# A change to a kernel

A Trainium2 kernel in raw Bass. Each change is traced through the code before it is run; then its result is given, and at the end why.

## The inputs

From the reference program:

~~~python
kernel_name = 'mk_xattn_ffn_d1_seqx_r2_a49de9'
~~~

The reference program's inputs, by name, type and shape:

~~~text
x: float32 [2, 2048, 512]
ctx_768: float32 [2, 77, 384]
L0_xattn_Wq: float32 [512, 512]
L0_xattn_Wk: float32 [384, 512]
L0_xattn_Wv: float32 [384, 512]
L0_xattn_Wo: float32 [512, 512]
L0_xattn_bo: float32 [512]
L0_ffn_gate_w: float32 [8, 512]
L0_ffn_w1: float32 [8, 512, 2048]
L0_ffn_w2: float32 [8, 2048, 512]
~~~

## The kernel

This version passes the check below. Parts that the changes do not touch are left out, as marked.

~~~python
import concourse.bass as bass
from concourse import mybir
from concourse.alu_op_type import AluOpType as ALU
from contextlib import ExitStack
F32 = mybir.dt.float32
F32R = mybir.dt.float32r
BF16 = mybir.dt.bfloat16
U32 = mybir.dt.uint32
ACT = mybir.ActivationFunctionType
AX = mybir.AxisListType
P = 128
B, S, D = 2, 2048, 512
H, HD = 8, 64
J, CK = 77, 384
E, F = 8, 2048
CAP = 2 * S // E
KD, KC, KF = D // P, CK // P, F // P
HJ = H * J
HALF = HJ // 2
MAIN, REST = 6 * J, 2 * J
PAIR = 2 * J
CH = [(c * P, min(P, HJ - c * P)) for c in range(-(-HJ // P))]
NCH = len(CH)
WC = NCH * P
TPB = 2
NT = S // P
NBLK = B * NT // TPB
COLS = B * E
CT = CAP // P
EPS = 1e-5
CAND = 3
ROUNDS = 15
NV = 5
def xattn_expert_choice(nc, x, ctx, wq, wk, wv, wo, bo, gate_w, w1, w2, out):
    xn2_rows = nc.dram_tensor("xn2_rows", (B * S, D), F32, kind="Internal").ap()
# ... lines 36 to 39 left out
    top = ExitStack()
    with top:
        def sb(scope, name, shape, dt=F32):
            return scope.enter_context(nc.sbuf_tensor(name, shape, dt))
        def sem(name):
            return top.enter_context(nc.semaphore(name))
        ident = sb(top, "ident", [P, P])
        ones_bf = sb(top, "ones_bf", [P, P], BF16)
        before_bf = sb(top, "before_bf", [P, P], BF16)
        col_iota = sb(top, "col_iota", [P, P], BF16)
        quarter_iota = sb(top, "quarter_iota", [P, CT], BF16)
        part_iota = sb(top, "part_iota", [P, 1], BF16)
# ... lines 52 to 57 stand in the diff
        tok_idx = sb(top, "tok_idx", [P, COLS, CT], U32)
        tok_gate = sb(top, "tok_gate", [P, COLS, CT])
        XB = sb(top, "XB", [P, 2, TPB, D])
        rows_in = XB[:].rearrange("p b t d -> p (b t) d")
        assert 2 * TPB == CT
        ps = top.enter_context(nc.psum_tensor("ps", [P, 8, 512], F32))
# ... lines 64 to 69 left out
        cnt = sb(top, "cnt", [P, E * CAND], BF16)
# ... lines 71 to 98 left out
        BH = sb(attn, "BH", [P, B, NCH, D], F32R)
        BL = sb(attn, "BL", [P, B, NCH, D], F32R)
# ... lines 101 to 114 left out
        c_const = sem("c_const")
# ... lines 116 to 126 left out
        def fold_bufs(n):
            kind, b, c = folds[n]
            pair = ps[:, 2 * (n % 4):2 * (n % 4) + 2, :]
            if kind == "A":
                src = pair[:, :, 0:HALF]
                hi, lo = (t[:, b, c, :].rearrange("p (h j) -> p h j", h=2) for t in (AH, AL))
            else:
                src = pair[:, 0, :]
                hi, lo = BH[:, b, c, :], BL[:, b, c, :]
            return src, hi, lo
        with nc.Block() as block:
            @block.sync
            def _(sp):
# ... lines 140 to 145 left out
                for t in range(TPB):
                    sp.dma_start(bo_rows[:, t, :], bo.partition_broadcast(P)).then_inc(d_bo, 16)
                sp.wait_ge(d_bo, 16 * TPB)
            @block.gpsimd
            def _(pool):
# ... lines 151 to 155 left out
                pool.wait_ge(c_zero, 2)
                pool.affine_select(out=before_bf[:], in_=before_f[:], compare_op=ALU.is_gt, fill=0.0, base=0,
                                   pattern=[[1, P]], channel_multiplier=-1).then_inc(c_const, 1)
# ... lines 159 to 164 stand in the diff
                          allow_small_or_imprecise_dtypes=True).then_inc(c_const, 1)
                pool.iota(part_iota[:], pattern=[[0, 1]], base=0, channel_multiplier=1,
                          allow_small_or_imprecise_dtypes=True).then_inc(c_const, 1)
                pool.iota(tile_iota[:], pattern=[[NT, B], [0, E], [1, NT]], base=0, channel_multiplier=0,
                          allow_small_or_imprecise_dtypes=True).then_inc(c_const, 1)
            @block.tensor
            def _(pe):
# ... lines 172 to 193 left out
                for t in range(KD):
                    bank = (0, 1, 6, 7)[t]
# ... lines 196 to 218 left out
            def _(act):
                for n in range(len(folds)):
                    act.wait_ge(p_fold, n + 1)
                    src, hi, _ = fold_bufs(n)
                    nc.scalar.activation(hi, src, ACT.Copy).then_inc(e_hi, 1)
            @block.vector
            def _(dve):
# ... lines 226 to 232 left out
                for m, (dst, step, bank) in enumerate(((kx, 0, 2), (vx, PAIR, 4))):
                    dve.wait_ge(p_kv, m + 1)
                    for t in range(KD):
                        for h in range(2):
                            at = step * t + h * J
# ... lines 238 to 246 left out
                for n in range(len(folds)):
                    dve.wait_ge(e_hi, n + 1)
                    src, hi, lo = fold_bufs(n)
                    nc.vector.tensor_tensor(lo, src, hi.bitcast(F32), ALU.subtract).then_inc(e_lo, 1)
        init.close()
        tiles = ExitStack()
        XR = sb(tiles, "XR", [P, 2, TPB, D])
        XN = sb(tiles, "XN", [P, TPB, D])
        xTh = sb(tiles, "xTh", [P, TPB, D], F32R)
        xTl = sb(tiles, "xTl", [P, TPB, D], F32R)
        PR = sb(tiles, "PR", [P, TPB, H, J])
        pTh = sb(tiles, "pTh", [P, TPB, NCH, P], F32R)
        pTl = sb(tiles, "pTl", [P, TPB, NCH, P], F32R)
        X1 = sb(tiles, "X1", [P, 2, TPB, D])
        XN2 = sb(tiles, "XN2", [P, 2, TPB, D])
        xn2T = sb(tiles, "xn2T", [P, TPB, D])
        st1 = sb(tiles, "st1", [P, TPB, 6])
        mv1 = sb(tiles, "mv1", [P, TPB, 2])
        rs1 = sb(tiles, "rs1", [P, TPB])
        ve1 = sb(tiles, "ve1", [P, TPB])
        st2 = sb(tiles, "st2", [P, TPB, 6])
# ... lines 268 to 273 stand in the diff
        gmax = sb(tiles, "gmax", [P, TPB])
        gexp = sb(tiles, "gexp", [P, TPB, E])
        gsub = sb(tiles, "gsub", [P, TPB, E])
        gsum = sb(tiles, "gsum", [P, TPB])
        grec = sb(tiles, "grec", [P, TPB])
        d_x = [sem(f"d_x{i}") for i in range(2)]
# ... lines 280 to 290 stand in the diff
        def steps(eng, body):
            for i in range(FIRST, LOOP[0]):
                body(i, i % 2, i // 2, lambda n: 0 <= n < NBLK)
            with eng.Fori(LOOP[0] // 2, LOOP[1] // 2, 1) as k:
                for u in range(2):
# ... lines 296 to 316 stand in the diff
            if not isinstance(i, int):
                return None
            k = (i - GATED) * SLOTS + slot - (SLOTS - 1)
            return k if 0 <= k < ROUNDS else None
# ... lines 321 to 327 stand in the diff
            ins.then_inc(s_link, 1)
            nc.vector.wait_ge(s_link, chained[0])
        def u32(t):
            return t[:].bitcast(U32)
        def spread(t):
            return t[:].unsqueeze(2).broadcast_to([P, E, NT])
        def each_cand(t):
# ... lines 335 to 341 stand in the diff
            dve.wait_ge(s_kept, n)
            nc.vector.tensor_reduce(best[:], kept[:], AX.X, ALU.max).then_inc(s_best, 1)
            dve.wait_ge(s_best, n)
            nc.vector.tensor_tensor(thr[:], thr[:], best[:], ALU.max).then_inc(s_thr, 1)
        def dve_round(dve, b, k):
            n = b * ROUNDS + k + 1
            if k == 0:
                dve.wait_ge(v_gate, (b + 1) * (NBLK // B))
# ... lines 350 to 364 left out
            nc.vector.tensor_tensor(hit[:], probs[:, b].unsqueeze(2).broadcast_to(shape),
                                    cand[:].unsqueeze(3).broadcast_to(shape), ALU.is_ge).then_inc(s_hit, 1)
            nc.vector.tensor_scalar(u32(bits), u32(bits), 2, None, ALU.logical_shift_right).then_inc(s_bits, 1)
            dve.wait_ge(s_hit, n)
            with nc.allow_low_precision(reason="counts up to 16 are exact in bfloat16"):
                nc.vector.tensor_reduce(cnt[:], hit[:].rearrange("p e m t -> p (e m) t"), AX.X,
# ... lines 371 to 377 stand in the diff
            nc.vector.tensor_tensor(tied[:], probs[:, b], spread(thr), ALU.is_equal)
            link(nc.vector.tensor_tensor(above[:], probs[:, b], spread(thr), ALU.is_gt))
            with nc.allow_low_precision(reason="counts up to 16 are exact in bfloat16"):
                nc.vector.tensor_reduce(cnt[:, 0:E], above[:], AX.X, ALU.add).then_inc(s_mask, 1)
        def pe_before(pe, b, m):
            pe.wait_ge(s_mask, 2 * b + m + 1)
            inside, sums, counts, _ = choice(BANK[b])
            if m == 0:
                nc.tensor.matmul(counts[:, 0:E], ones_bf[:], cnt[:, 0:E], start=True, stop=True)
            flat = (tied, chosen)[m][:].rearrange("p c t -> p (c t)")
            nc.tensor.matmul(inside, before_bf[:], flat, start=True, stop=True)
            nc.tensor.matmul(sums, ones_bf[:], flat, start=True, stop=True).then_inc(s_before, 1)
        def dve_places(dve, b, m):
            dve.wait_ge(s_before, 2 * b + m + 1)
            inside, sums, _, _ = choice(BANK[b])
            link(nc.vector.tensor_tensor_scan(run[:].rearrange("p c t -> p (c t)"),
                                              chain[:].rearrange("p c t -> p (c t)"), sums, 0.0, ALU.mult, ALU.add))
            link(nc.vector.tensor_tensor(run2[:], run[:], sums.rearrange("p (c t) -> p c t", t=NT), ALU.subtract))
            nc.vector.tensor_tensor(place[:], run2[:], inside.rearrange("p (c t) -> p c t", t=NT),
                                    ALU.add).then_inc(s_placed, 1)
            dve.wait_ge(s_placed, 2 * b + m + 1)
        def dve_chosen(dve, b):
            dve.wait_ge(s_before, 2 * b + 1)
            nc.vector.tensor_scalar(room[:], choice(BANK[b])[2][:, 0:E], -1.0, float(CAP), ALU.mult, ALU.add)
            dve_places(dve, b, 0)
            link(nc.vector.tensor_tensor(q1[:], place[:], spread(room), ALU.is_lt))
            link(nc.vector.tensor_tensor(q2[:], q1[:], tied[:], ALU.mult))
            nc.vector.tensor_tensor(chosen[:], q2[:], above[:], ALU.add).then_inc(s_mask, 1)
# ... lines 406 to 423 left out
        def dve_vals(b):
            shape = [P, E * NT, CT]
            def each(t):
                return t.unsqueeze(2).broadcast_to(shape)
            link(nc.vector.tensor_tensor(inq[:].rearrange("p c t q -> p (c t) q"),
                                         each(quarter[:].rearrange("p c t -> p (c t)")),
                                         quarter_iota[:].unsqueeze(1).broadcast_to(shape), ALU.is_equal))
            numbers = [part_iota[:].broadcast_to([P, E * NT]), tile_iota[:, b].rearrange("p e t -> p (e t)"),
                       *(g[:].rearrange("p c t -> p (c t)") for g in gp)]
            for v, number in enumerate(numbers):
                last = nc.vector.tensor_tensor(vals[:, b, :, :, v, :].rearrange("p c t q -> p (c t) q"),
                                               inq[:].rearrange("p c t q -> p (c t) q"), each(number), ALU.mult)
            last.then_inc(s_vals, 1)
# ... lines 437 to 440 left out
        def dve_one_hot(c):
            shape = [P, NT, P]
            nc.vector.tensor_tensor(hot[:], rows_flat[:, bass.ds(c * NT, NT)].unsqueeze(2).broadcast_to(shape),
                                    col_iota[:].unsqueeze(1).broadcast_to(shape), ALU.is_equal).then_inc(h_hot, 1)
        def pe_lookup(pe, c, bank):
            pe.wait_ge(h_hot, c + 1)
            for t in range(NT):
                last = nc.tensor.matmul(choice(bank)[3], hot[:, t, :],
                                        vals_flat[:, bass.ds(c * (NT * NV * CT) + t * NV * CT, NV * CT)],
                                        start=(t == 0), stop=(t == NT - 1))
            last.then_inc(h_used, 1)
        def dve_found(dve, c, bank):
            dve.wait_ge(h_used, c + 1)
            nc.vector.tensor_copy(found[:].rearrange("p v q -> p (v q)"), choice(bank)[3]).then_inc(h_found, 1)
            dve.wait_ge(h_found, c + 1)
            nc.vector.tensor_tensor(fsum[:], found[:, 2, :], found[:, 3, :], ALU.add).then_inc(h_fsum, 1)
            nc.vector.scalar_tensor_tensor(out=flat_idx[:, bass.ds(c * CT, CT)], in0=found[:, 1, :], scalar=float(P),
                                           in1=found[:, 0, :], op0=ALU.mult, op1=ALU.add)
            dve.wait_ge(h_fsum, c + 1)
            nc.vector.tensor_tensor(flat_gate[:, bass.ds(c * CT, CT)], fsum[:], found[:, 4, :],
                                    ALU.add).then_inc(h_idx, 1)
# ... lines 462 to 474 left out
        def sp_weights(sp, i, e, g, wait):
# ... lines 476 to 478 left out
            sp.dma_start(w1_raw[:, g % 2], a).then_inc(f_raw[g % 2], 16)
            sp.dma_start(w2_raw[:, g % 2], b).then_inc(f_raw[g % 2], 16)
        def sp_attention(sp):
            def step(i, u, half, has):
# ... lines 483 to 489 left out
                for kind, n in lanes:
                    if kind == "x":
# ... lines 492 to 498 stand in the diff
                        free = sp.snap(n - 1)
                        if early(i, n, 2):
                            sp.wait_ge(v_x1, free)
                        sp.dma_start(XR[:, 1 - u], src).then_inc(d_xr[1 - u], 16)
                    else:
# ... lines 504 to 510 stand in the diff
            def early(i, n, k):
                return n >= k if isinstance(n, int) else True
            for n in range(2):
                sp.dma_start(XB[:, n], x_blk[n]).then_inc(d_x[n], 16)
# ... lines 515 to 519 left out
            for i in range(NBLK - 4, LAST + 1):
                step(i, i % 2, i // 2, lambda n: 0 <= n < NBLK)
                if i == NBLK - 4:
# ... lines 523 to 547 stand in the diff
            nc.scalar.activation(gexp[:], gsub[:], ACT.Exp).then_inc(a_gexp, 1)
# ... lines 549 to 569 stand in the diff
        def stats(src, st, done):
            for t in range(TPB):
                last = nc.vector.bn_stats(st[:, t, :], src[:, t, :])
            last.then_inc(done, 1)
# ... lines 574 to 584 stand in the diff
            nc.vector.tensor_reduce(gmax[:], scores, AX.X, ALU.max).then_inc(v_gmax, 1)
            dve.wait_ge(v_gmax, n + 1)
            nc.vector.tensor_tensor(gsub[:], scores, gmax[:].unsqueeze(2).broadcast_to([P, TPB, E]),
                                    ALU.subtract).then_inc(v_gsub, 1)
        def dve_gate(dve, n):
            dve.wait_ge(a_gexp, n + 1)
            nc.vector.tensor_reduce(gsum[:], gexp[:], AX.X, ALU.add).then_inc(v_gsum, 1)
            dve.wait_ge(v_gsum, n + 1)
            nc.vector.reciprocal(grec[:], gsum[:]).then_inc(v_grec, 1)
            dve.wait_ge(v_grec, n + 1)
            b, pair = n // (NBLK // B), n % (NBLK // B) if isinstance(n, int) else n & (NBLK // B - 1)
            flat = probs[:].rearrange("p b e t -> p (b e t)")
            for t in range(TPB):
                to = b * (E * NT) + pair * TPB + t
# ... lines 599 to 631 stand in the diff
                elif has(i - 2):
# ... lines 633 to 699 stand in the diff
            for t in range(TPB):
                for dk in range(KD):
                    last = nc.tensor.matmul(scores[:, t, :], xn2T[:, t, dk * P:(dk + 1) * P], gwT[:, dk, :],
                                            start=(dk == 0), stop=(dk == KD - 1))
            last.then_inc(p_g, 1)
        def pe_xn2T(u):
            for t in range(TPB):
                for dk in range(KD):
                    last = nc.tensor.transpose(ps[:, 6 + t, dk * P:(dk + 1) * P],
                                               XN2[:, u, t, dk * P:(dk + 1) * P], ident[:])
            last.then_inc(p_xn2T, 1)
        def pe_attention(pe):
            def three(psum, pairs, **kw):
                n = len(pairs)
                for k, (wh, wl, mh, ml) in enumerate(pairs):
                    nc.tensor.matmul(psum, wh, mh, start=(k == 0), stop=False, **kw)
# ... lines 716 to 744 stand in the diff
                        batch = i // (NBLK // B)
                        base = [batch * KD * HJ + dk * HJ for dk in range(KD)]
                    else:
                        base0 = pe.snap(i // (NBLK // B) * (KD * HJ))
# ... lines 749 to 773 stand in the diff
                        for dk in range(KD):
                            last = nc.tensor.transpose(ps[:, 6 + t, dk * P:(dk + 1) * P],
                                                       XN[:, t, dk * P:(dk + 1) * P], ident[:])
                    last.then_inc(p_xT, 1)
                if has(i - 1):
                    pe.wait_ge(v_pTl, i)
                    if has(i - 2):
                        pe.wait_ge(v_x1, i - 1)
                    n = i - 1
                    if isinstance(n, int):
                        batch = n // (NBLK // B)
                        base = [(batch * NCH + c) * D for c in range(NCH)]
                    else:
                        base0 = pe.snap(n // (NBLK // B) * (NCH * D))
                        base = [base0 + c * D for c in range(NCH)]
                    fh, fl = (m[:].rearrange("p b k n -> p (b k n)") for m in (BH, BL))
                    for t in range(TPB):
                        last = three(ps[:, 4 + t, :],
# ... lines 792 to 807 stand in the diff
        ffn = ExitStack()
        SLOTS1, SLOTS2 = 4, 8
# ... lines 810 to 821 left out
        EB = KD * CAP
# ... lines 823 to 838 left out
        def pool_experts(pool):
            def gather(i, first):
                if not first:
                    passed(pool, f_rows, i * CT * 16)
                pool.wait_ge(h_idx, i + 1)
# ... lines 844 to 850 stand in the diff
                    passed(pool, f_tr, i * KD)
                src = xn2_rows[0:S, :] if first else xn2_rows
                for c in range(CT):
                    pool.indirect_dma_start(out=rows_in[:, c, :], out_offset=None, in_=src,
                                            in_offset=bass.IndirectOffsetOnAxis(ap=gidx[:, c:c + 1], axis=0),
                                            ).then_inc(f_rows, 16)
            def body(i, more):
                if more:
                    gather(i + 1, False)
                pool.tensor_copy(sidx[:], flat_idx[:, bass.ds(i * CT, CT)]).then_inc(f_sidx, 1)
# ... lines 861 to 863 left out
                for c in range(CT):
                    pool.indirect_dma_start(out=out_rows,
                                            out_offset=bass.IndirectOffsetOnAxis(ap=sidx[:, c:c + 1], axis=0),
                                            in_=Y[:, c, :], in_offset=None, compute_op=ALU.add,
                                            ).then_inc(f_scat, 16)
# ... lines 869 to 875 stand in the diff
            columns(pool, body)
        def act_experts(act):
            def weights(i, f, wait1, wait2):
# ... lines 879 to 881 left out
                if wait1 is not None:
                    act.wait_ge(f_up, wait1)
                nc.scalar.activation(w1h[:, f % SLOTS1], w1_raw[:, g % 2, :, j * P:(j + 1) * P],
                                     ACT.Copy).then_inc(f_w1h, 1)
                if wait2 is not None:
                    act.wait_ge(f_down, wait2)
                nc.scalar.activation(w2h[:, f % SLOTS2], w2_raw[:, g % 2, j, :], ACT.Copy).then_inc(f_w2h, 1)
            def token_chunk(i, k, bank):
                act.wait_ge(f_tr, i * KD + k + 1)
                half = (i & 1) * EB
                nc.scalar.activation(flat_eTh[:, bass.ds(half + k * CAP, CAP)], ps[:, bank, :],
                                     ACT.Copy).then_inc(f_eTh, 1)
            def body(i, more):
# ... lines 895 to 913 left out
                for c in range(CT // 2, CT):
                    last = nc.scalar.activation(Y[:, c, :], ps[:, c, :], ACT.Copy,
                                                scale=flat_gate[:, bass.ds(i * CT + c, 1)])
                last.then_inc(f_ya, 1)
# ... lines 918 to 923 stand in the diff
        def dve_experts(dve):
            def weights(f, n):
                g, j = divmod(f, GF)
                dve.wait_ge(f_w1h, n + 1)
                nc.vector.tensor_tensor(w1l[:, f % SLOTS1], w1_raw[:, g % 2, :, j * P:(j + 1) * P],
                                        w1h[:, f % SLOTS1].bitcast(F32), ALU.subtract).then_inc(f_w1l, 1)
                dve.wait_ge(f_w2h, n + 1)
                nc.vector.tensor_tensor(w2l[:, f % SLOTS2], w2_raw[:, g % 2, j, :],
                                        w2h[:, f % SLOTS2].bitcast(F32), ALU.subtract).then_inc(f_w2l, 1)
            def token_chunk(i, k, bank):
                dve.wait_ge(f_eTh, i * KD + k + 1)
                at = bass.ds((i & 1) * EB + k * CAP, CAP)
                nc.vector.tensor_tensor(flat_eTl[:, at], ps[:, bank, :], flat_eTh[:, at].bitcast(F32),
                                        ALU.subtract).then_inc(f_eTl, 1)
            def body(i, more):
# ... lines 939 to 976 left out
                for c in range(CT // 2):
                    last = nc.vector.tensor_scalar(Y[:, c, :], ps[:, c, :], flat_gate[:, bass.ds(i * CT + c, 1)],
                                                   None, ALU.mult)
                last.then_inc(f_yd, 1)
# ... lines 981 to 988 stand in the diff
            columns(dve, body)
        def pe_experts(pe):
            def transposes(i, k, bank):
# ... lines 992 to 1026 left out
            def body(i, more):
                halves[0] = (i & 1) * EB if isinstance(i, int) else pe.snap((i & 1) * EB)
                for f in range(KF):
# ... lines 1030 to 1036 stand in the diff
                        pe.wait_ge(a_xn2T, NBLK)
                        pe_gate(gate_sc7)
                    if q is not None and q - 1 in ROUNDS_AT:
# ... lines 1040 to 1097 left out
~~~

## The check

Each version is built for the chip and then run in the instruction-level simulator with its race detector on. The run must end, and the outputs must be finite and agree with the reference within bounds. A version can fail by a data race, a semaphore race, a deadlock, NaN or inf, wrong values, a read of memory that it has not written, or a refusal by the build. The simulator fills memory that was never written with NaN and refuses most reads of bytes that still belong to an earlier tile.

## Change 1, to the kernel above

~~~diff
--- before.py
+++ after.py
@@ -52,6 +52,7 @@
         tile_iota = sb(top, "tile_iota", [P, B, E, NT], BF16)
         eps_c = sb(top, "eps_c", [P, TPB])
         pow_c = sb(top, "pow_c", [P, TPB])
+        minus_c = sb(top, "minus_c", [P, TPB])
         bo_rows = sb(top, "bo_rows", [P, TPB, D])
         gwT = sb(top, "gwT", [P, KD, E])
         probs = sb(top, "probs", [P, B, E, NT])
@@ -159,6 +160,7 @@
                 pool.memset(ones_bf[:], 1.0).then_inc(c_const, 1)
                 pool.memset(eps_c[:], EPS).then_inc(c_const, 1)
                 pool.memset(pow_c[:], -0.5).then_inc(c_const, 1)
+                pool.memset(minus_c[:], -1.0).then_inc(c_const, 1)
                 pool.iota(col_iota[:], pattern=[[1, P]], base=0, channel_multiplier=0,
                           allow_small_or_imprecise_dtypes=True).then_inc(c_const, 1)
                 pool.iota(quarter_iota[:], pattern=[[1, CT]], base=0, channel_multiplier=0,
@@ -268,6 +270,9 @@
         mv2 = sb(tiles, "mv2", [P, TPB, 2])
         rs2 = sb(tiles, "rs2", [P, TPB])
         ve2 = sb(tiles, "ve2", [P, TPB])
+        nb1 = sb(tiles, "nb1", [P, TPB])
+        nb2 = sb(tiles, "nb2", [P, TPB])
+        nmax = sb(tiles, "nmax", [P, TPB, H])
         smax = sb(tiles, "smax", [P, TPB, H])
         ssum = sb(tiles, "ssum", [P, TPB * H])
         srec = sb(tiles, "srec", [P, TPB * H])
@@ -280,11 +285,11 @@
         d_xr = [sem(f"d_xr{i}") for i in range(2)]
         d_x1 = [sem(f"d_x1{i}") for i in range(2)]
         d_xn2 = [sem(f"d_xn2{i}") for i in range(2)]
-        (v_st1, v_mv1, g_ve1, g_rs1, v_xn, p_xT, a_xTh, v_xTl, p_s, v_max, v_sub, a_exp, v_sum, v_rec, g_prob,
-         p_pT, a_pTh, v_pTl, p_o, g_xr, v_x1, v_st2, v_mv2, g_ve2, g_rs2, v_xn2, p_xn2T, a_xn2T, p_g,
-         v_gmax, v_gsub, a_gexp, v_gsum, v_grec, v_gate) = (sem(n) for n in (
-             "v_st1 v_mv1 g_ve1 g_rs1 v_xn p_xT a_xTh v_xTl p_s v_max v_sub a_exp v_sum v_rec g_prob "
-             "p_pT a_pTh v_pTl p_o g_xr v_x1 v_st2 v_mv2 g_ve2 g_rs2 v_xn2 p_xn2T a_xn2T p_g "
+        (v_st1, v_mv1, g_ve1, g_rs1, g_nb1, a_xn, p_xT, a_xTh, v_xTl, p_s, v_max, v_nmax, a_exp, v_rec, g_prob,
+         p_pT, a_tails, v_tails, a_pTh, v_pTl, p_o, g_xr, v_x1, v_st2, v_mv2, g_ve2, g_rs2, g_nb2, a_xn2, p_xn2T,
+         a_xn2T, p_g, v_gmax, v_gsub, a_gexp, v_gsum, v_grec, v_gate) = (sem(n) for n in (
+             "v_st1 v_mv1 g_ve1 g_rs1 g_nb1 a_xn p_xT a_xTh v_xTl p_s v_max v_nmax a_exp v_rec g_prob "
+             "p_pT a_tails v_tails a_pTh v_pTl p_o g_xr v_x1 v_st2 v_mv2 g_ve2 g_rs2 g_nb2 a_xn2 p_xn2T a_xn2T p_g "
              "v_gmax v_gsub a_gexp v_gsum v_grec v_gate").split())
         FIRST, LAST = -2, NBLK
         LOOP = (4, NBLK // B + 2)
@@ -296,21 +301,19 @@
                     body(2 * k + u, u, k, lambda n: True)
             for i in range(LOOP[1], LAST + 1):
                 body(i, i % 2, i // 2, lambda n: 0 <= n < NBLK)
-        def scores(t, part):
-            return (ps[:, 2 * t, 0:MAIN], ps[:, 1, t * REST:(t + 1) * REST])[part]
-        SCORES = (ps[:, 0:4:2, 0:MAIN].rearrange("p t (h j) -> p t h j", j=J),
-                  ps[:, 1, 0:TPB * REST].rearrange("p (t h j) -> p t h j", t=TPB, j=J))
-        HEADS = ((0, MAIN // J), (MAIN // J, H))
+        def tile_scores(t):
+            return ps[:, 2 * t:2 * t + 2, 0:HALF].rearrange("p s (h j) -> p s h j", j=J)
         TAIL = CH[-1][1]
-        tails = ps[0:TAIL, 3, 0:TPB * P].rearrange("p (t q) -> p t q", q=P)
-        gate_sc, gate_sc7 = (ps[:, bank, 0:TPB * E].rearrange("p (t e) -> p t e", e=E) for bank in (3, 7))
+        tails = ps[0:TAIL, 1:3, HALF:HALF + P]
+        gate_sc = ps[:, 3, HALF:HALF + TPB * E].rearrange("p (t e) -> p t e", e=E)
+        gate_sc7 = ps[:, 7, 0:TPB * E].rearrange("p (t e) -> p t e", e=E)
         (s_init, s_bits, s_cand, s_hit, s_cnt, s_tot, s_kept, s_best, s_thr, s_link, s_mask, s_before, s_placed, s_vals, h_hot,
          h_used, h_found, h_fsum, h_idx) = (sem(n) for n in (
              "s_init s_bits s_cand s_hit s_cnt s_tot s_kept s_best s_thr s_link s_mask s_before s_placed s_vals h_hot "
              "h_used h_found h_fsum h_idx").split())
-        SLOTS = 4
+        SLOTS = 3
         GATED = NBLK // B + 2
-        CHOICE = GATED + (ROUNDS + 1) // SLOTS
+        CHOICE = GATED + ROUNDS // SLOTS
         def at(i, n):
             return isinstance(i, int) and i == n
         def round_at(i, slot):
@@ -321,7 +324,9 @@
         def choice(bank):
             inside, sums = ps[:, bank, 128:128 + E * NT], ps[:, bank, 256:256 + E * NT]
             return inside, sums, ps[:, bank, 384:384 + E * CAND], ps[:, bank, 416:416 + NV * CT]
-        BANK = (3, 7)
+        BANK = (0, 7)
+        def round_bank(b, k):
+            return BANK[1] if b == 1 else 0 if k % SLOTS == 0 else 3
         chained = [0]
         def link(ins):
             chained[0] += 1
@@ -335,7 +340,7 @@
             return t.unsqueeze(2).broadcast_to([P, E, CAND])
         def dve_narrow(dve, b, k):
             n = b * ROUNDS + k + 1
-            counts = choice(BANK[b])[2].rearrange("p (e m) -> p e m", m=CAND)
+            counts = choice(round_bank(b, k))[2].rearrange("p (e m) -> p e m", m=CAND)
             dve.wait_ge(s_tot, n)
             nc.vector.scalar_tensor_tensor(out=kept[:], in0=counts, scalar=float(CAP), in1=cand[:],
                                            op0=ALU.is_ge, op1=ALU.mult).then_inc(s_kept, 1)
@@ -371,7 +376,7 @@
                                         ALU.add).then_inc(s_cnt, 1)
         def pe_round(pe, b, k):
             pe.wait_ge(s_cnt, b * ROUNDS + k + 1)
-            nc.tensor.matmul(choice(BANK[b])[2], ones_bf[:], cnt[:], start=True, stop=True).then_inc(s_tot, 1)
+            nc.tensor.matmul(choice(round_bank(b, k))[2], ones_bf[:], cnt[:], start=True, stop=True).then_inc(s_tot, 1)
         def dve_masks(dve, b):
             dve_narrow(dve, b, ROUNDS - 1)
             dve.wait_ge(s_thr, (b + 1) * ROUNDS)
@@ -492,7 +497,7 @@
                         src = x_blk[n]
                         free = sp.snap(n - 1)
                         if early(i, n, 2):
-                            sp.wait_ge(v_xn, free)
+                            sp.wait_ge(a_xn, free)
                         sp.dma_start(XB[:, u], src).then_inc(d_x[u], 16)
                     elif kind == "xr":
                         src = x_blk[n]
@@ -504,7 +509,7 @@
                         to1, to2, done = out_blk[n], xn2_blk[n], sp.snap(n + 1)
                         sp.wait_ge(v_x1, done)
                         sp.dma_start(to1, X1[:, u]).then_inc(d_x1[u], 16)
-                        sp.wait_ge(v_xn2, done)
+                        sp.wait_ge(a_xn2, done)
                         sp.dma_start(to2, XN2[:, u]).then_inc(d_xn2[u], 16)
             def has_(has, n):
                 return has(n) if isinstance(n, int) else True
@@ -523,25 +528,30 @@
                     for g in range(2):
                         sp_weights(sp, 0, 0, g, False)
             step(LAST + 1, (LAST + 1) % 2, (LAST + 1) // 2, lambda n: 0 <= n < NBLK)
-        def pool_rstd(pool, mv, ve, rs, ready, mid, done, n):
+        def pool_rstd(pool, mv, ve, rs, nb, ready, mid, scaled, done, used, n):
             pool.wait_ge(ready, n + 1)
+            if not isinstance(n, int) or n > 0:
+                pool.wait_ge(used, n)
+            pool.tensor_tensor(nb[:], mv[:, :, 0], minus_c[:], ALU.mult)
             pool.tensor_tensor(ve[:], mv[:, :, 1], eps_c[:], ALU.add).then_inc(mid, 1)
             pool.wait_ge(mid, n + 1)
-            pool.tensor_tensor(rs[:], ve[:], pow_c[:], ALU.pow).then_inc(done, 1)
+            pool.tensor_tensor(rs[:], ve[:], pow_c[:], ALU.pow).then_inc(scaled, 1)
+            pool.wait_ge(scaled, n + 1)
+            pool.tensor_tensor(nb[:], nb[:], rs[:], ALU.mult).then_inc(done, 1)
         def pool_attention(pool):
             def step(i, u, half, has):
                 if has(i - 1):
                     pool.wait_ge(d_xr[1 - u], 16 * half + 16 * u)
                     pool.tensor_tensor(XR[:, 1 - u], XR[:, 1 - u], bo_rows[:], ALU.add).then_inc(g_xr, 1)
                 if has(i - 2):
-                    pool_rstd(pool, mv2, ve2, rs2, v_mv2, g_ve2, g_rs2, i - 2)
+                    pool_rstd(pool, mv2, ve2, rs2, nb2, v_mv2, g_ve2, g_rs2, g_nb2, a_xn2, i - 2)
                 if has(i + 2):
-                    pool_rstd(pool, mv1, ve1, rs1, v_mv1, g_ve1, g_rs1, i + 2)
+                    pool_rstd(pool, mv1, ve1, rs1, nb1, v_mv1, g_ve1, g_rs1, g_nb1, a_xn, i + 2)
                 if has(i):
-                    pool.wait_ge(v_rec, i + 1)
-                    p = PR[:].rearrange("p t h j -> p (t h) j")
-                    pool.tensor_tensor(p, p, srec[:].unsqueeze(2).broadcast_to([P, TPB * H, J]),
-                                       ALU.mult).then_inc(g_prob, 1)
+                    for t in range(TPB):
+                        pool.wait_ge(v_rec, 2 * i + t + 1)
+                        over = srec[:, t * H:(t + 1) * H].unsqueeze(2).broadcast_to([P, H, J])
+                        pool.tensor_tensor(PR[:, t], PR[:, t], over, ALU.mult).then_inc(g_prob, 1)
             steps(pool, step)
         def act_gate_exp(act, n):
             act.wait_ge(v_gsub, n + 1)
@@ -549,21 +559,42 @@
         def act_xn2T(act, n):
             act.wait_ge(p_xn2T, n + 1)
             nc.scalar.activation(xn2T[:], ps[:, 6:8, :], ACT.Copy).then_inc(a_xn2T, 1)
+        def act_normalise(act, src, rs, nb, dst, ready, done, n):
+            act.wait_ge(ready, n + 1)
+            for t in range(TPB):
+                last = nc.scalar.activation(dst[:, t, :], src[:, t, :], ACT.Identity, bias=nb[:, t:t + 1],
+                                            scale=rs[:, t:t + 1])
+            last.then_inc(done, 1)
         def act_attention(act):
+            def exp(i, t):
+                act.wait_ge(v_nmax, 2 * i + t + 1)
+                for h in range(H):
+                    last = nc.scalar.activation(PR[:, t, h, :], tile_scores(t)[:, h // 4, h % 4, :], ACT.Exp,
+                                                bias=nmax[:, t, h:h + 1], scale=HD ** -0.5,
+                                                accum_out=ssum[:, t * H + h:t * H + h + 1])
+                last.then_inc(a_exp, 1)
             def step(i, u, half, has):
                 if has(i - 1):
                     act.wait_ge(p_pT, i)
+                    nc.scalar.activation(pTh[0:TAIL, :, NCH - 1, :], tails, ACT.Copy).then_inc(a_tails, 1)
                     nc.scalar.activation(pTh[:, :, 0:NCH - 1, :],
-                                         ps[:, 6:8, :].rearrange("p t (c q) -> p t c q", q=P), ACT.Copy)
-                    nc.scalar.activation(pTh[0:TAIL, :, NCH - 1, :], tails, ACT.Copy).then_inc(a_pTh, 1)
+                                         ps[:, 6:8, :].rearrange("p t (c q) -> p t c q", q=P),
+                                         ACT.Copy).then_inc(a_pTh, 1)
+                if has(i - 3):
+                    act_gate_exp(act, i - 3)
+                if has(i - 2):
+                    if not isinstance(i, int) or i >= 4:
+                        act.wait_ge(d_xn2[u], 16 * half - 16)
+                    act_normalise(act, X1[:, u], rs2, nb2, XN2[:, u], g_nb2, a_xn2, i - 2)
+                if has(i):
+                    exp(i, 0)
                 if has(i + 1):
                     act.wait_ge(p_xT, i + 2)
                     nc.scalar.activation(xTh[:], ps[:, 6:8, :], ACT.Copy).then_inc(a_xTh, 1)
                 if has(i):
-                    act.wait_ge(v_sub, i + 1)
-                    nc.scalar.activation(PR[:], PR[:], ACT.Exp, scale=HD ** -0.5).then_inc(a_exp, 1)
-                if has(i - 3):
-                    act_gate_exp(act, i - 3)
+                    exp(i, 1)
+                if has(i + 2):
+                    act_normalise(act, XB[:, u], rs1, nb1, XN, g_nb1, a_xn, i + 2)
                 if has(i - 2):
                     act_xn2T(act, i - 2)
             steps(act, step)
@@ -574,11 +605,6 @@
         def aggregate(st, mv, done):
             for t in range(TPB):
                 last = nc.vector.bn_aggr(mv[:, t, :], st[:, t, :])
-            last.then_inc(done, 1)
-        def normalise(src, mv, rs, dst, done):
-            for t in range(TPB):
-                last = nc.vector.tensor_scalar(dst[:, t, :], src[:, t, :], mv[:, t, 0:1], rs[:, t:t + 1],
-                                               ALU.subtract, ALU.mult)
             last.then_inc(done, 1)
         def dve_gate_scores(dve, n, scores):
             dve.wait_ge(p_g, n + 1)
@@ -599,33 +625,44 @@
                 last = nc.vector.tensor_scalar(flat[:, bass.ds(to, E, step=NT)], gexp[:, t, :],
                                                grec[:, t:t + 1], None, ALU.mult)
             last.then_inc(v_gate, 1)
+        def dve_x1(dve, n, u, stored):
+            dve.wait_ge(p_o, n + 1)
+            dve.wait_ge(g_xr, n + 1)
+            if stored is not None:
+                dve.wait_ge(d_x1[u], stored)
+            nc.vector.tensor_tensor(X1[:, u], ps[:, 4:6, :], XR[:, u], ALU.add).then_inc(v_x1, 1)
+            dve.wait_ge(v_x1, n + 1)
+            stats(X1[:, u], st2, v_st2)
         def dve_attention(dve):
             def step(i, u, half, has):
+                if round_at(i, 0) is not None:
+                    dve_round(dve, 0, round_at(i, 0))
+                if at(i, CHOICE + 1):
+                    dve_chosen(dve, 0)
                 if has(i - 1):
+                    dve.wait_ge(a_tails, i)
+                    nc.vector.tensor_tensor(pTl[0:TAIL, :, NCH - 1, :], tails,
+                                            pTh[0:TAIL, :, NCH - 1, :].bitcast(F32),
+                                            ALU.subtract).then_inc(v_tails, 1)
                     dve.wait_ge(a_pTh, i)
                     nc.vector.tensor_tensor(pTl[:, :, 0:NCH - 1, :],
                                             ps[:, 6:8, :].rearrange("p t (c q) -> p t c q", q=P),
-                                            pTh[:, :, 0:NCH - 1, :].bitcast(F32), ALU.subtract)
-                    nc.vector.tensor_tensor(pTl[0:TAIL, :, NCH - 1, :], tails,
-                                            pTh[0:TAIL, :, NCH - 1, :].bitcast(F32),
-                                            ALU.subtract).then_inc(v_pTl, 1)
-                if round_at(i, 0) is not None:
-                    dve_round(dve, 0, round_at(i, 0))
+                                            pTh[:, :, 0:NCH - 1, :].bitcast(F32), ALU.subtract).then_inc(v_pTl, 1)
+                if round_at(i, 1) is not None:
+                    dve_round(dve, 0, round_at(i, 1))
                 if at(i, CHOICE + 1):
+                    dve_places(dve, 0, 1)
                     dve_rows(dve, 0)
-                if at(i, CHOICE + 2):
-                    dve_found(dve, 0, BANK[0])
+                    dve_vals(0)
+                    dve_one_hot(0)
+                if has(i - 3):
+                    dve_gate_scores(dve, i - 3, gate_sc)
                 if has(i - 2):
-                    dve.wait_ge(p_o, i - 1)
-                    dve.wait_ge(g_xr, i - 1)
-                    if not isinstance(i, int) or i >= 4:
-                        dve.wait_ge(d_x1[u], 16 * half - 16)
-                        dve.wait_ge(d_xn2[u], 16 * half - 16)
-                    nc.vector.tensor_tensor(X1[:, u], ps[:, 4:6, :], XR[:, u], ALU.add).then_inc(v_x1, 1)
-                    dve.wait_ge(v_x1, i - 1)
-                    stats(X1[:, u], st2, v_st2)
+                    dve_x1(dve, i - 2, u, 16 * half - 16 if not isinstance(i, int) or i >= 4 else None)
                 if has(i + 2):
                     dve.wait_ge(d_x[u], 16 * half + 32)
+                    if has(i + 1):
+                        dve.wait_ge(g_nb1, i + 2)
                     if has(i - 2):
                         dve.wait_ge(v_st2, i - 1)
                     stats(XB[:, u], st1, v_st1)
@@ -633,67 +670,45 @@
                     dve.wait_ge(v_st2, i - 1)
                 if has(i - 2):
                     aggregate(st2, mv2, v_mv2)
-                if has(i + 2):
-                    dve.wait_ge(v_st1, i + 3)
-                if has(i - 2):
-                    dve.wait_ge(g_rs2, i - 1)
-                    normalise(X1[:, u], mv2, rs2, XN2[:, u], v_xn2)
-                if round_at(i, 1) is not None:
-                    dve_round(dve, 0, round_at(i, 1))
-                if has(i + 2):
-                    aggregate(st1, mv1, v_mv1)
+                if at(i, CHOICE + 1):
+                    dve_found(dve, 0, BANK[0])
                 if has(i):
-                    dve.wait_ge(p_s, i + 1)
-                    for sc, (h0, h1) in zip(SCORES, HEADS):
-                        last = nc.vector.tensor_reduce(smax[:, :, h0:h1], sc, AX.X, ALU.max)
-                    last.then_inc(v_max, 1)
-                    dve.wait_ge(v_max, i + 1)
-                    for sc, (h0, h1) in zip(SCORES, HEADS):
-                        top_of = smax[:, :, h0:h1].unsqueeze(3).broadcast_to([P, TPB, h1 - h0, J])
-                        last = nc.vector.tensor_tensor(PR[:, :, h0:h1, :], sc, top_of, ALU.subtract)
-                    last.then_inc(v_sub, 1)
-                if has(i - 3):
-                    dve_gate_scores(dve, i - 3, gate_sc)
-                if round_at(i, 2) is not None:
-                    dve_round(dve, 0, round_at(i, 2))
-                if at(i, CHOICE):
-                    dve_masks(dve, 0)
+                    for t in range(TPB):
+                        if t == 0 and has(i + 2):
+                            dve.wait_ge(v_st1, i + 3)
+                        dve.wait_ge(p_s, 2 * i + t + 1)
+                        nc.vector.tensor_reduce(smax[:, t, :].rearrange("p (s h) -> p s h", s=2), tile_scores(t),
+                                                AX.X, ALU.max).then_inc(v_max, 1)
+                        if t == 0 and has(i + 2):
+                            aggregate(st1, mv1, v_mv1)
+                        dve.wait_ge(v_max, 2 * i + t + 1)
+                        nc.vector.tensor_scalar(nmax[:, t, :], smax[:, t, :], -HD ** -0.5, None,
+                                                ALU.mult).then_inc(v_nmax, 1)
+                        if t == 0 and has(i - 3):
+                            dve_gate(dve, i - 3)
+                else:
+                    if has(i + 2):
+                        dve.wait_ge(v_st1, i + 3)
+                        aggregate(st1, mv1, v_mv1)
+                    if has(i - 3):
+                        dve_gate(dve, i - 3)
                 if has(i + 1):
                     dve.wait_ge(a_xTh, i + 2)
                     nc.vector.tensor_tensor(xTl[:], ps[:, 6:8, :], xTh[:].bitcast(F32),
                                             ALU.subtract).then_inc(v_xTl, 1)
                 if has(i):
-                    dve.wait_ge(a_exp, i + 1)
-                    nc.vector.tensor_reduce(ssum[:], PR[:].rearrange("p t h j -> p (t h) j"), AX.X,
-                                            ALU.add).then_inc(v_sum, 1)
-                    dve.wait_ge(v_sum, i + 1)
-                    nc.vector.reciprocal(srec[:], ssum[:]).then_inc(v_rec, 1)
-                if has(i + 2):
-                    dve.wait_ge(g_rs1, i + 3)
-                    if has(i + 1):
-                        dve.wait_ge(p_xT, i + 2)
-                    normalise(XB[:, u], mv1, rs1, XN, v_xn)
-                if has(i - 3):
-                    dve_gate(dve, i - 3)
-                if round_at(i, 3) is not None:
-                    dve_round(dve, 0, round_at(i, 3))
+                    for t in range(TPB):
+                        dve.wait_ge(a_exp, 2 * i + t + 1)
+                        nc.vector.reciprocal(srec[:, t * H:(t + 1) * H],
+                                             ssum[:, t * H:(t + 1) * H]).then_inc(v_rec, 1)
+                if round_at(i, 2) is not None:
+                    dve_round(dve, 0, round_at(i, 2))
                 if at(i, GATED + 1):
                     dve_gate_parts(0)
                 if at(i, CHOICE):
-                    dve_chosen(dve, 0)
-                    dve_places(dve, 0, 1)
-                if at(i, CHOICE + 1):
-                    dve_vals(0)
-                    dve_one_hot(0)
+                    dve_masks(dve, 0)
             steps(dve, step)
-            u = (NBLK - 1) % 2
-            dve.wait_ge(p_o, NBLK)
-            dve.wait_ge(g_xr, NBLK)
-            dve.wait_ge(d_x1[u], 16 * (NBLK // 2 - 1))
-            dve.wait_ge(d_xn2[u], 16 * (NBLK // 2 - 1))
-            nc.vector.tensor_tensor(X1[:, u], ps[:, 4:6, :], XR[:, u], ALU.add).then_inc(v_x1, 1)
-            dve.wait_ge(v_x1, NBLK)
-            stats(X1[:, u], st2, v_st2)
+            dve_x1(dve, NBLK - 1, (NBLK - 1) % 2, 16 * (NBLK // 2 - 1))
             dve.wait_ge(v_st2, NBLK)
             aggregate(st2, mv2, v_mv2)
         def pe_gate(scores):
@@ -716,29 +731,37 @@
                     nc.tensor.matmul(psum, wh, ml, start=False, stop=False, **kw)
                     last = nc.tensor.matmul(psum, wl, mh, start=False, stop=(k == n - 1), **kw)
                 return last
+            def second_norm(i, u, has):
+                pe.wait_ge(a_xn2, i - 1)
+                if has(i + 1):
+                    pe.wait_ge(v_xTl, i + 2)
+                pe_xn2T(u)
             def step(i, u, half, has):
-                if round_at(i - 1, 3) is not None:
-                    pe_round(pe, 0, round_at(i - 1, 3))
+                if round_at(i - 1, 2) is not None:
+                    pe_round(pe, 0, round_at(i - 1, 2))
                 if at(i, CHOICE + 1):
-                    pe_before(pe, 0, 1)
-                    pe.wait_ge(s_placed, 2)
-                if at(i, CHOICE + 2):
-                    pe.wait_ge(s_vals, 1)
-                    pe_lookup(pe, 0, BANK[0])
+                    pe_before(pe, 0, 0)
                 if has(i - 1):
-                    pe.wait_ge(g_prob, i)
+                    pe.wait_ge(g_prob, 2 * i - 1)
                     if has(i - 3):
                         pe.wait_ge(a_xn2T, i - 2)
                     elif has(i):
                         pe.wait_ge(v_xTl, i + 1)
-                    if has(i - 4):
-                        pe.wait_ge(v_gsub, i - 3)
                     flat = PR[:].rearrange("p t h j -> p (t h j)")
                     for t in range(TPB):
+                        if t:
+                            pe.wait_ge(g_prob, 2 * i)
                         for c, (c0, n) in enumerate(CH):
                             dst = tails[:, t, :] if c == NCH - 1 else ps[:, 6 + t, c0:c0 + P]
                             last = nc.tensor.transpose(dst, flat[:, t * HJ + c0:t * HJ + c0 + n], ident[:])
                     last.then_inc(p_pT, 1)
+                if has(i - 3):
+                    pe.wait_ge(a_xn2T, i - 2)
+                    pe_gate(gate_sc)
+                if round_at(i, 0) is not None:
+                    pe_round(pe, 0, round_at(i, 0))
+                if at(i, CHOICE + 1):
+                    pe_before(pe, 0, 1)
                 if has(i):
                     pe.wait_ge(v_xTl, i + 1)
                     if isinstance(i, int):
@@ -749,25 +772,21 @@
                         base = [base0 + dk * HJ for dk in range(KD)]
                     fh, fl = (m[:].rearrange("p b k n -> p (b k n)") for m in (AH, AL))
                     for t in range(TPB):
-                        for part, (c0, n) in enumerate(((0, MAIN), (MAIN, REST))):
-                            last = three(scores(t, part),
+                        for part in range(2):
+                            if has(i - 1) and (t, part) == (0, 1):
+                                pe.wait_ge(v_tails, i)
+                            if has(i - 3) and (t, part) == (1, 1):
+                                pe.wait_ge(v_gsub, i - 2)
+                            if round_at(i, 1) is not None and (t, part) == (1, 1):
+                                pe_round(pe, 0, round_at(i, 1))
+                            last = three(ps[:, 2 * t + part, 0:HALF],
                                          [(xTh[:, t, dk * P:(dk + 1) * P], xTl[:, t, dk * P:(dk + 1) * P],
-                                           fh[:, bass.ds(base[dk] + c0, n)], fl[:, bass.ds(base[dk] + c0, n)])
+                                           fh[:, bass.ds(base[dk] + part * HALF, HALF)],
+                                           fl[:, bass.ds(base[dk] + part * HALF, HALF)])
                                           for dk in range(KD)])
-                        if t == 0 and round_at(i, 0) is not None:
-                            pe_round(pe, 0, round_at(i, 0))
-                    last.then_inc(p_s, 1)
-                if round_at(i, 1) is not None:
-                    pe_round(pe, 0, round_at(i, 1))
-                if has(i - 3):
-                    pe.wait_ge(a_xn2T, i - 2)
-                    if at(i, CHOICE + 2):
-                        pe.wait_ge(h_found, 1)
-                    if has(i - 1):
-                        pe.wait_ge(v_pTl, i)
-                    pe_gate(gate_sc)
+                        last.then_inc(p_s, 1)
                 if has(i + 1):
-                    pe.wait_ge(v_xn, i + 2)
+                    pe.wait_ge(a_xn, i + 2)
                     if has(i - 1):
                         pe.wait_ge(v_pTl, i)
                     for t in range(TPB):
@@ -792,16 +811,15 @@
                                      [(pTh[0:k, t, c, :], pTl[0:k, t, c, :],
                                        fh[0:k, bass.ds(base[c], D)], fl[0:k, bass.ds(base[c], D)])
                                       for c, (_, k) in enumerate(CH)])
-                        if t == 0 and round_at(i, 2) is not None:
-                            pe_round(pe, 0, round_at(i, 2))
-                        if t == 0 and at(i, CHOICE):
-                            pe_before(pe, 0, 0)
+                        if t == 0 and has(i - 2) and not at(i, NBLK):
+                            second_norm(i, u, has)
                     last.then_inc(p_o, 1)
-                if has(i - 2):
-                    pe.wait_ge(v_xn2, i - 1)
-                    if has(i + 1):
-                        pe.wait_ge(v_xTl, i + 2)
-                    pe_xn2T(u)
+                elif has(i - 2):
+                    second_norm(i, u, has)
+                if at(i, CHOICE + 1):
+                    pe.wait_ge(s_vals, 1)
+                    pe_lookup(pe, 0, BANK[0])
+                    second_norm(i, u, has)
             steps(pe, step)
         tiles.close()
         attn.close()
@@ -844,7 +862,7 @@
                 pool.tensor_copy(gidx[:], flat_idx[:, bass.ds(i * CT, CT)]).then_inc(f_gidx, 1)
                 passed(pool, f_gidx, i + 1)
                 if first:
-                    pool.wait_ge(v_xn, NBLK)
+                    pool.wait_ge(a_xn, NBLK)
                     for u in range(2):
                         pool.wait_ge(d_xn2[u], 16 * NBLK // B // 2)
                 else:
@@ -869,7 +887,7 @@
                     passed(pool, f_scat, (i * CT + c + 1) * 16)
                 pool.sem_inc(f_yfree, 1)
             gather(0, True)
-            pool_rstd(pool, mv2, ve2, rs2, v_mv2, g_ve2, g_rs2, NBLK - 1)
+            pool_rstd(pool, mv2, ve2, rs2, nb2, v_mv2, g_ve2, g_rs2, g_nb2, a_xn2, NBLK - 1)
             for u in range(2):
                 pool.wait_ge(d_xn2[u], 16 * NBLK // 2)
                 pool.wait_ge(d_x1[u], 16 * NBLK // 2)
@@ -918,6 +936,9 @@
             act.wait_ge(p_o, NBLK)
             for f in range(2):
                 weights(0, f, None, None)
+            u = (NBLK - 1) % 2
+            act.wait_ge(d_xn2[u], 16 * (NBLK // 2 - 1))
+            act_normalise(act, X1[:, u], rs2, nb2, XN2[:, u], g_nb2, a_xn2, NBLK - 1)
             for k in range(KD):
                 token_chunk(0, k, k)
             columns(act, body)
@@ -981,8 +1002,6 @@
             dve.sem_inc(f_yfree, 1)
             for f in range(2):
                 weights(f, f)
-            dve.wait_ge(g_rs2, NBLK)
-            normalise(X1[:, (NBLK - 1) % 2], mv2, rs2, XN2[:, (NBLK - 1) % 2], v_xn2)
             dve_gate_scores(dve, NBLK - 2, gate_sc7)
             for k in range(KD):
                 token_chunk(0, k, k)
@@ -1030,7 +1049,7 @@
                     up(i, f)
                     q = i * KF + f if isinstance(i, int) else None
                     if at(i, 0) and f == 0:
-                        pe.wait_ge(v_xn2, NBLK)
+                        pe.wait_ge(a_xn2, NBLK)
                         pe.wait_ge(v_gsub, NBLK - 1)
                         pe_xn2T((NBLK - 1) % 2)
                     if at(i, 0) and f == 1:
~~~

### Trace

1. The hunks in order.
- Top buffers: adds `minus_c`, with one more Pool memset incrementing `c_const`.
- Tile buffers: adds `nb1`, `nb2`, `nmax`.
- Semaphores: `v_xn`, `v_xn2`, `v_sub`, `v_sum` go. `g_nb1`, `g_nb2`, `a_xn`, `a_xn2`, `v_nmax`, `a_tails`, `v_tails` come.
- PSUM: scores of tile t in banks 2t and 2t+1, columns 0:308. Tails in banks 1 and 2, columns 308:436. `gate_sc` in bank 3 from column 308.
- Rounds: `SLOTS` 4 to 3, `CHOICE = GATED + ROUNDS // SLOTS`, `BANK = (0, 7)`, `round_bank`.
- SP: waits on `a_xn`, `a_xn2`.
- Pool: `pool_rstd` also makes `nb`; probabilities are scaled per tile.
- ACT: both normalisations, and per-head Exp with bias and `accum_out`.
- DVE: normalisations and the subtraction go, `dve_x1` is new, rounds move.
- PE: transposes, gate, rounds, scores and `second_norm` are reordered.
- Experts: last block's normalisation moves to ACT.

2. Constants: NT = 16, NBLK = 16, HALF = 308, NCH = 5, TAIL = 104, GATED = 10, CHOICE = 15, LAST = 16, so CHOICE + 1 = 16 = NBLK. `round_at` gives k = 3(i-10) + slot - 2: k = 0 at i = 10 slot 2, k = 14 at i = 15 slot 1. All 15 rounds occur, and `dve_masks` at the end of step 15 narrows round 14.

3. Do the banks of the rounds agree? Slot 2 has k % 3 == 0 and uses bank 0; slots 0 and 1 use bank 3. The slot-2 matmul runs at the top of the next PE step behind `s_cnt`, which follows both `a_exp` waits on DVE, so tile 0's Exp has left bank 0. The scores then write bank 0 after `pe_round` of slot 0, whose count follows the narrowing. In bank 3, scores (1,1) wait for `v_gsub` and the slot-1 count. The narrowing of that count comes after `a_exp`, hence after `p_s`. The next `pe_gate` follows the slot-2 round's `s_cnt`, or at step 16 the `s_mask` wait of the first `pe_before`. No two engines meet in one bank here.

4. Are the tails safe? Tile 0's tail goes to bank 1 after `g_prob >= 2*i-1`, which covers Exp of tile 0 (banks 0 and 1). Tile 1's goes to bank 2 after `g_prob >= 2*i`. Scores (0,1) wait for `v_tails`, and DVE reads the tails after `a_tails`, so ACT and DVE do not overlap there. Bank 2 is written later than (0,1) on PE. Closed.

5. The Exp operands: `bias=nmax[:, t, h:h+1]` is a [128,1] pointer, and `scale` is an immediate. `nmax` is -scale times the maximum. `accum_out` into `ssum` gives the row sum, and the Trainium skill lists an accumulator output for ACTIVATE. DVE rewrites `nmax` for block i+1 only after waiting for `a_exp` of block i. ACT rewrites `ssum` after `p_pT`, which follows `g_prob`, which follows `v_rec`. Closed.

6. `pool_rstd`: `nb` is written first, then `ve` carries the `mid` increment, then `rs` and `nb` follow waits. All four operands lie on the same partitions, so each Q7 core reads only its own share. `rs` and `nb` are overwritten only after `pool.wait_ge(used, n)`, and `used` is ACT's normalisation count. Closed for `rs` and `nb`.

7. Who protects `mv1`, which Pool reads and DVE rewrites? At step i DVE waits `dve.wait_ge(g_nb1, i + 2)` before block i+2's statistics. That count covers block i+1's last Pool instruction. Closed. XN is rewritten by ACT only after its own `act.wait_ge(p_xT, i + 2)`. XB is reloaded after `a_xn`.

8. Who protects `mv2`? The removed lines were `dve.wait_ge(g_rs2, i - 1)` in the DVE step. The new DVE code has no wait on `g_rs2` or `g_nb2`. In a middle step, i = 8, `aggregate(st2, mv2, v_mv2)` is for block 6, and Pool's reads of `mv2` for block 5 must be over. DVE first runs `dve_gate_scores(dve, 5, gate_sc)`, which waits `p_g >= 6`. That comes after PE's `a_xn2T >= 6`, then `p_xn2T`, then `a_xn2 >= 6`, then ACT's wait `g_nb2 >= 6`. The chain closes through the gate of block i-3. At i = 2 there is no earlier block.

9. Does that chain also cover the last one? At i = 16 DVE runs the gate scores of block 13, then `aggregate` for block 14, raising `v_mv2` to 15. After `steps`, it runs `dve_x1(dve, NBLK - 1, ...)`, waits `v_st2 >= 16` and runs `aggregate(st2, mv2, v_mv2)` for block 15. The gate scores of block 14 stand only in `dve_experts`, after this aggregate. So another link must place Pool's block-14 reads, `mv[:, :, 0]` and `mv[:, :, 1]`, before it.

10. DVE's waits between the two aggregates, one at a time:
- `h_used >= 1` in `dve_found`: PE's lookup comes before `second_norm(i, u, has)` in the CHOICE + 1 branch, so PE has not yet waited for `a_xn2 >= 15`.
- `h_found` and `h_fsum`: DVE's own.
- `a_gexp >= 14` in `dve_gate(13)`: ACT issues `act_gate_exp(act, i - 3)` before the block-14 normalisation with its `g_nb2 >= 15`.
- `p_o >= 16`: `second_norm` inside the output loop is excluded by `not at(i, NBLK)`, so these matmuls precede the wait on `a_xn2`. Their other waits are `v_pTl` and `v_x1 >= 15`.
- `g_xr >= 16`: Pool's step 16 increments it in the `has(i - 1)` part, before `pool_rstd(..., i - 2)`.
- `d_x1[1] >= 112`: seven stores, the last for block 13, sent after `v_x1 >= 14`.
- `v_x1` and `v_st2`: DVE's own.
None comes from Pool after its block-14 reads, nor from ACT or PE after a wait for them.

11. Could the earlier wait `v_mv2` order it? Pool waits for `v_mv2 >= 15`, which puts its reads after DVE's block-14 aggregate, not before the block-15 one. Pool also waits for `a_xn2 >= 14` first, which can delay it. A completion of block 13 says nothing of block 14. The Trainium skill states that engines run in parallel and synchronise only through semaphores. Thus DVE's write of `mv2` and Pool's two reads are unordered. The same SBUF bytes are involved, with no second buffer.

12. X1 in the same tail: `dve_x1` for block 15 rewrites X1[1], last read by ACT for block 13. The gate scores of block 13 at step 16 order that. Closed; only `mv2`, whose previous use is one block back, is exposed.

13. Cycle at step 16? `dve_chosen` waits for the first `pe_before`, whose mask came from step 15. The second mask feeds PE's second `pe_before`. `dve_vals` and `dve_one_hot` need nothing further from PE. `v_x1` 15 needs only `p_o` 15. PE then finishes `p_o` 16, does the lookup, and `dve_found` proceeds. Pool's `gather(0, True)` needs `h_idx` 1, which follows. ACT's last normalisation waits for `g_nb2` 16 after its first weights. No cycle appears. No wait on `c_const` is printed; its new memset is an additional increment in the block.

14. Weighing: arithmetic, banks and waits close in the steady loop. The fault is the lost ordering between Pool's block-14 reads of `mv2` and DVE's block-15 `aggregate`. It exists on every schedule as a missing order, even if timing usually lets Pool finish first and leaves the values right. A race detector that goes by ordering is expected to report it.

Verdict before the run: it fails with a data race (chance of passing: 12 in 100).

### Result

The version failed with a data race.

~~~text
RaceCondition: Single-core race (core 0)
WRITE(mv2) without proper synchronization with prior op READ(mv2) which is Pool instruction #186, but this WRITE is only synchronized with Pool instructions through #185.
Prior Instruction I-810 :  PL TensorTensor wait:S[a_xn2]>=14 out=[dt.float32@nb2_set:[[2, 128], [1, 2]]] in=[dt.float32@mv2_set:[[4, 128], [2, 2]], dt.float32@minus_c_set:[[2, 128], [1, 2]]] op=AluOpType.mult 
Current Instruction I-2956 : DVE BNStatsAggregate wait:S[v_st2]>=16 out=[dt.float32@mv2_set:[[4, 128], [1, 2]]] in=[dt.float32@st2_set:[[12, 128], [1, 6]]] 
~~~

## Trying a fix

Step 10 found this. Pool instruction #186, I-810, is block 14's `nb` product behind `a_xn2 >= 14`; DVE's I-2956 is block 15's aggregate behind `v_st2 >= 16`, synchronised only through #185. The repair is a DVE wait for `g_nb2 >= 15` there; the loop's gate chain covers earlier blocks.

~~~diff
--- before.py
+++ after.py
@@ -710,4 +710,5 @@
             steps(dve, step)
             dve_x1(dve, NBLK - 1, (NBLK - 1) % 2, 16 * (NBLK // 2 - 1))
+            dve.wait_ge(g_nb2, NBLK - 1)
             dve.wait_ge(v_st2, NBLK)
             aggregate(st2, mv2, v_mv2)
~~~

Pool raises `g_nb2` to 15 with block 14's last product, after both reads of `mv2`. That needs `v_mv2 >= 15` and `a_xn2 >= 14`, neither of which needs block 15's aggregate, so no cycle arises. Count 16 comes only after that aggregate. The remaining risk is a second fault in the left-out expert lines, such as the placement of `nb2` under the later buffers. Chance of passing: 77 in 100.

The patched version passed the check.

The pass confirms that the added wait closes the race on `mv2`, and that the forecast's risk in the left-out expert lines did not show in the simulator; the patched version was not run on a chip. The patch cures the fault. It gives up only the overlap of block 15's `aggregate` with Pool's work on block 14. The wait would also do inside `dve_x1`'s caller after `v_st2 >= 16`, still before that aggregate.

## Why change 1 failed

The deciding rule is that engines are ordered only by semaphores, which the Trainium skill's architecture page states. Before the change, `dve.wait_ge(g_rs2, i - 1)` in the DVE step reached 15 at step 16, after Pool's last read of `mv2` for block 14. A chip could be harmed too: a late Pool could make block 14's scale or bias, wholly or in part, from block 15's statistics, and ACT would normalise with them. How often timing would expose this was not measured.

The trace in hindsight. Steps 8 to 11 decided it. The list in step 10 omits `v_gsum` and `v_grec` in `dve_gate`; both are DVE's own, so its conclusion stands.

Step 13 is false where it says "`v_x1` 15 needs only `p_o` 15". `dve_x1` for block 14 also waits `g_xr >= 15` and `d_x1[0] >= 112`. Neither makes a cycle, so its conclusion stands. The same step leaves waits on `c_const` open, as none is printed; the patched version keeps the new memset and passes, which settles that and the doubt about a deadlock in the simulator. The message names only the first of Pool's two reads of `mv2`; the second follows from the code.

To carry over. When a consumer moves to another engine and its wait goes with it, check what now orders the next overwrite of each single-buffered operand. Check this apart for the code after the loop, where a chain through a later stage of an earlier block may be missing.
